# A change to a kernel

A Trainium2 kernel in Tile for eight cores. Each change is traced through the code before it is run; then its result is given, and at the end why.

## The inputs

From the reference program:

~~~python
kernel_name = 'mk_adj_resnorm_d1_adj_r2_177c25'
_drawn_inputs = setup_float32
def setup_float32(seed: int=0):
    np.random.seed(seed)
    _w = jnp.asarray
    def _rec_inputs():
        import jax
        import jax.numpy as jnp
        _gk = jax.random.key(0)
        x = -0.0002928 + 1 * jax.random.normal(jax.random.fold_in(_gk, 1), (4096, 256), jnp.float32)
        _a = jax.random.bernoulli(jax.random.fold_in(_gk, 2), 0.000976562, (4096, 4096))
        _a = jnp.logical_or(_a, jnp.eye(4096, dtype=bool))
        _af = _a.astype(jnp.float32)
        adj = _af
        return (x, adj)
    x, adj = _rec_inputs()
    def _L0_gnn_setup():
        import jax, jax.numpy as jnp
        import numpy as np
        N = 4096
        F_IN = 256
        F_OUT = 256
        DENSITY = 0.01
        key = jax.random.key(0)
        k_x, k_adj, k_w, k_b = jax.random.split(key, 4)
        input_features = jax.random.normal(k_x, (N, F_IN), dtype=jnp.float32)
        adj = (jax.random.uniform(k_adj, (N, N)) < DENSITY).astype(jnp.float32)
        idx = jnp.arange(N)
        adj = adj.at[idx, idx].set(1.0)
        W = jax.random.normal(k_w, (F_IN, F_OUT), dtype=jnp.float32) / np.sqrt(F_IN)
        b = jax.random.normal(k_b, (F_OUT,), dtype=jnp.float32) * 0.01
        return {'input_features': input_features, 'adj': adj, 'W': W, 'b': b}
    _L0_gnn_all = _L0_gnn_setup()
    _L0_gnn_in = {k: v for k, v in _L0_gnn_all.items() if k in ('W', 'b')}
    del _L0_gnn_all
    return {'x': x, 'adj': adj, 'L0_gnn_W': _L0_gnn_in['W'], 'L0_gnn_b': _L0_gnn_in['b']}
def setup_float32(seed=0):
    import zlib
    import numpy as np
    out = dict(_drawn_inputs(seed))
    spreads = {}
    factors = {'L0_gnn_b': 5.607}
    for name, (base, spread) in spreads.items():
        noise = np.random.default_rng([zlib.crc32(name.encode()), seed]).standard_normal(out[name].shape)
        drawn = base * np.exp(spread * noise) if base else spread * noise
        out[name] = jnp.asarray(drawn.astype(out[name].dtype))
    for name, factor in factors.items():
        out[name] = (out[name] * factor).astype(out[name].dtype)
    return out
def setup_inputs():
    return {k: jnp.asarray(v).astype(jnp.bfloat16) for k, v in setup_float32(0).items()}
~~~

## The kernel

This version passes the check below.

~~~python
import contextlib
import ml_dtypes
import numpy as np
import concourse.bass as bass
from concourse import mybir
from concourse.libnrt import (
    PhysicalAddress,
    get_dma_mask_from_physical,
    logical_to_physical_core_id,
)
BF16 = mybir.dt.bfloat16
F32 = mybir.dt.float32
U32 = mybir.dt.uint32
ALU = mybir.AluOpType
ACTF = mybir.ActivationFunctionType
AX = mybir.AxisListType
ENG = mybir.EngineType
N, F = 4096, 256
ROWS = N // 8
XW = 2 * F + 2
YW = F + 2
YP = 384
def input_shard_spec():
    return {"adj": (("hbm", "core_a"), "core_b")}
def _phys(arm, rank):
    return logical_to_physical_core_id(
        arm.logical - arm.logical % 8 + rank, arm.node_id_4, trn_type="TRN2"
    )
def _target(arm, rank):
    phys = _phys(arm, rank)
    pa = PhysicalAddress.from_phys(phys)
    return dict(
        pid=pa.pnc,
        routing_id=pa.rid,
        dma_engine_mask=get_dma_mask_from_physical(arm.pa.phys, phys),
    )
def _incs(arm, rank):
    return bin(get_dma_mask_from_physical(_phys(arm, rank), arm.pa.phys)).count("1")
def _slot(rank):
    return 4 * ((rank // 2) % 2) + 2 * (rank % 2) + rank // 4
PARTS = [(1, 4), (4, 8)]
def _part(slot):
    return [lo <= slot < hi for lo, hi in PARTS].index(True)
def kernel(tc, ins, outs):
    nc = tc.nc
    x, adj = ins["x"], ins["adj"]
    W, b = ins["L0_gnn_W"], ins["L0_gnn_b"]
    out = outs[0]
    cst = np.zeros((128, 256), np.float32)
    msk = np.zeros((128, 6), np.float32)
    cst[:, :128] = np.eye(128)
    for i in range(128):
        for j in range(4):
            cst[32 * j + (i % 64) // 2, 128 + i] = 1.0
        msk[i, 2 * (i // 64) + i % 2] = 1.0
        msk[i, 4 + i % 2] = 1.0
    cst_dram = nc.inline_tensor(cst.astype(ml_dtypes.bfloat16), name="cst_c")
    msk_dram = nc.inline_tensor(msk, name="msk_c")
    km_np = np.zeros((2, 128, 2), np.float32)
    km_np[0, :, 0] = 1.0
    km_np[1, :, 1] = 1.0
    km_dram = nc.inline_tensor(km_np, name="km_c")
    with (
        tc.sbuf_pool(name="sb", bufs=1) as sb,
        tc.sbuf_pool(name="jk", bufs=2) as jk,
        tc.psum_pool(name="ps", bufs=1) as psp,
    ):
        U = [(wh, r, s) for s in range(2) for r in range(2) for wh in range(2)]
        X, B, AT = {}, {}, {}
        for s in range(2):
            X[s] = sb.tile([128, 4, XW], BF16, name=f"X{s}")
        for u in U:
            B[u] = [sb.tile([128, 4, 256], BF16, name="B%d%d%d%d" % (*u, h)) for h in range(2)]
            if u not in U[2:4]:
                AT[u] = sb.tile([128, 4, 256], U32, name="AT%d%d%d" % u)
        ATP = sb.tile([128, 2, 4, 256], U32, name="ATP")
        AT[U[2]], AT[U[3]] = ATP[:, 0], ATP[:, 1]
        def tl(nm, shape, dt=F32):
            return sb.tile(shape, dt, name=nm)
        cs = tl("cs", [128, 256])
        csb = tl("csb", [128, 256], BF16)
        msk_t = tl("msk", [128, 6])
        ident, spread, idb = cs[:, 0:128], cs[:, 128:256], csb[:, 0:128]
        smask, par = msk_t[:, 0:4], msk_t[:, 4:6]
        km = tl("km", [128, 2])
        qsel = tl("qsel", [128, 4], BF16)
        xres = [tl(f"xres{r}", [128, 2, F], BF16) for r in range(2)]
        Wt = tl("Wt", [128, 3, F], BF16)
        wz = tl("wz", [128, 512], BF16)
        eps = tl("eps", [128, 1])
        warm = tl("warm", [128, 1])
        gate = tl("gate", [1, 2])
        pd = tl("pd", [128, 3, 8])
        pd2 = tl("pd2", [128, 2, 2, 8])
        pdT = tl("pdT", [128, 32])
        pdr = tl("pdr", [128, 32])
        pdrT = tl("pdrT", [128, 32])
        pdm = tl("pdm", [128, 2, 4, 4])
        dg0 = tl("dg0", [128, 2])
        dg1 = tl("dg1", [128, 2])
        dg = [dg0, dg1]
        dsb = tl("dsb", [128, 128])
        fold4 = tl("fold4", [128, 4, 256], BF16)
        fold2 = tl("fold2", [128, 2, 256], BF16)
        fold1 = tl("fold1", [128, 256], BF16)
        halves = [tl(f"half{h}", [128, 2, 256], BF16) for h in range(2)]
        dTs = tl("dTs", [16, 128])
        drv = tl("drv", [128, 128])
        epsd = [tl(f"epsd{r}", [128, 2]) for r in range(2)]
        rdeg = [tl(f"rdeg{r}", [128, 2]) for r in range(2)]
        psend = [tl(f"psend{m}", [128, YW], BF16) for m in range(4)]
        prx = [tl(f"prx{m}", [128, YW], BF16) for m in range(4)]
        ybf = [tl(f"ybf{m}", [128, YP], BF16) for m in range(4)]
        gath = [tl(f"gath{m}", [128, 8, F], BF16) for m in range(4)]
        yo = [tl(f"yo{m}", [128, F], BF16)[:] if m < 3 else gath[m][:, 0] for m in range(4)]
        nc.vector.memset(wz[:], 0.0)
        for s in range(2):
            nc.vector.memset(X[s][:, :, 0 : XW : XW - 1], 1.0)
        nc.vector.memset(eps[:], 1e-5)
        nc.vector.memset(qsel[:], 0.0)
        for q in range(4):
            nc.vector.memset(qsel[32 * q : 32 * q + 32, q : q + 1], 1.0)
        nc.vector.memset(dsb[:], 0.0)
        nc.vector.memset(drv[:], 0.0)
        for m in range(4):
            nc.vector.memset(ybf[m][:, YW:YP], 0.0)
        nc.vector.memset(Wt[:, 2, :], 0.0)
        kv = (nc.vector.partition_id() // 2) % 2
        nc.vector.memset(gate[:, bass.ds(kv, 1)], 0.0)
        ctx = contextlib.ExitStack()
        with ctx:
            ctx.enter_context(
                tc.manual_schedule(
                    engines={ENG.PE, ENG.DVE, ENG.Activation, ENG.Pool, ENG.SP}
                )
            )
            rows = adj[:, :].rearrange(
                "(v r h i) (q s w) -> v r s h q i w", v=2, r=2, h=2, i=128, q=4, s=2
            )
            av = {(v, 0): rows[v][0] for v in range(2)}
            def load_a(u, hs=(0, 1)):
                wh, r, s = u
                for h in hs:
                    nc.sync.dma_start(out=B[u][h][:], in_=av[wh, r][s][h])
            def half_x(pid):
                return x[bass.ds(((pid // 2) % 2) * 2048, 2048), :].rearrange(
                    "(q s t c e) f -> s q c t (e f)", q=4, s=2, t=4, c=32, e=2
                )
            def load_xt(s, t, eng, xh):
                eng.dma_start(out=X[s][:, t, 1 : 2 * F + 1], in_=xh[s][:, :, t, :])
            load_a(U[0])
            pa = nc.scalar.partition_id()
            ka = (pa // 2) % 2
            nc.scalar.activation(warm[:], eps[:], ACTF.Abs_reciprocal_sqrt, bias=eps[:, 0:1])
            xa = half_x(pa)
            load_xt(0, 0, nc.scalar, xa)
            load_xt(0, 2, nc.scalar, xa)
            pg = nc.gpsimd.partition_id()
            xg = half_x(pg)
            load_xt(0, 1, nc.gpsimd, xg)
            cc = ctx.enter_context(
                tc.collective(
                    replica_groups=[list(range(8))],
                    shared_outs=[pdr[:], drv[:]] + [t[:] for t in prx + gath],
                    sems=15,
                )
            )
            pid = nc.sync.partition_id()
            nc.sync.dma_start(
                out=km[:],
                in_=km_dram[bass.ds((pid // 2) % 2, 1), :, :].rearrange("o p c -> (o p) c"),
            )
            load_a(U[1])
            xs = half_x(pid)
            load_xt(0, 3, nc.sync, xs)
            k = (pid // 2) % 2
            is0 = pid == 0
            for wh in range(2):
                off = (1 - k) * ROWS if wh == 0 else k * ROWS
                av[wh, 1] = adj[bass.ds(off + 256, 256), :].rearrange(
                    "(h i) (q s w) -> s h q i w", h=2, i=128, q=4, s=2
                )
            load_a(U[2])
            load_a(U[3])
            load_xt(1, 0, nc.sync, xs)
            load_a(U[4], (0,))
            load_xt(1, 1, nc.sync, xs)
            load_xt(1, 2, nc.sync, xs)
            load_xt(1, 3, nc.sync, xs)
            load_a(U[4], (1,))
            load_a(U[5])
            load_a(U[6])
            load_a(U[7])
            for h in range(0, 128, 32):
                nc.sync.dma_start(out=csb[h : h + 32, :], in_=cst_dram[h : h + 32, :])
            nc.sync.dma_start(out=msk_t[:], in_=msk_dram[:, :])
            bv = b[:].rearrange("(o f) -> o f", o=1)
            wv = W[:, :].rearrange("(h p) f -> p h f", p=128)
            nc.sync.dma_start(out=Wt[1:128, 0:2, :], in_=wv[0:127])
            nc.sync.dma_start(out=Wt[0:1, 1:3, :], in_=wv[127:128])
            nc.sync.dma_start(out=Wt[0:1, 0, :], in_=bv)
            nc.sync.dma_start(out=Wt[1:2, 2, :], in_=bv)
            own = (pid % 2) * 2048 + (pid // 4) * 1024 + k * 512
            def load_rows(r):
                nc.gpsimd.memset(xres[r][0:1, :, 0:1], 0.0)
                for m in range(2):
                    nc.sync.dma_start(
                        out=xres[r][:, m, :], in_=x[bass.ds(own + 256 * r + 128 * m, 128), :]
                    )
            accA = [psp.tile([128, 2, 512], F32, name=f"A{m}") for m in range(2)]
            accB = [
                [psp.tile([128, 512], F32, name=f"B{wh}{m}") for m in range(2)] for wh in range(2)
            ]
            dps = accB[1][1][:, 272 : 272 + 8].rearrange("p (q k) -> p q k", k=2)
            started = set()
            def acc(u, m):
                return accA[m][:, u[0], :] if u[1] == 0 else accB[u[0]][m][:]
            def compare(u, h, t=None):
                v = B[u][h][:].rearrange("p g w -> p (g w)")
                if t is not None:
                    v = B[u][h][:, :, 128 * t : 128 * t + 128]
                nc.vector.tensor_scalar(v, v, 0.0, None, op0=ALU.not_equal)
            def transp(u, h, t0=0, t1=4):
                src = B[u][h][:].rearrange("p g w -> p (g w)").bitcast(U32)
                src = src.rearrange("p (g t c) -> p t g c", g=4, t=4)[:, t0:t1]
                dst = AT[u][:, t0:t1, 128 * h : 128 * h + 128]
                nc.vector.transpose(dst.rearrange("p t (a g) -> p t g a", g=4), src)
            def degact(at, i, g=1):
                v = at.rearrange("p g t i -> p (g t i)").bitcast(BF16)
                v = v.rearrange("p (g t i z) -> p t z g i", g=g, t=4, z=2)
                for t in range(4):
                    for z in range(2):
                        junk = jk.tile([128, 2, 256], BF16, name="junk")
                        n = 2 * t + z
                        nc.scalar.activation(
                            junk[:, 0:g], v[:, t, z], ACTF.Copy, accum_out=pd[:, i, n : n + 1]
                        )
            def degpe(u):
                for kk in range(2):
                    for g in range(8):
                        nc.tensor.matmul(
                            dps[:, :, kk],
                            lhsT=B[u][g // 4][:, g % 4, 128 * kk : 128 * kk + 128],
                            rhs=qsel[:],
                            start=False,
                            stop=(u == U[7] and kk == 1 and g == 7),
                            skip_group_check=True,
                        )
            def fold_rows(u):
                a = fold4[:, 0:2, :]
                nc.gpsimd.tensor_tensor(a, B[u][0][:, 0:2, :], B[u][0][:, 2:4, :], op=ALU.add)
                c = fold4[:, 2:4, :]
                nc.gpsimd.tensor_tensor(c, B[u][1][:, 0:2, :], B[u][1][:, 2:4, :], op=ALU.add)
                nc.gpsimd.tensor_tensor(fold2[:], a, c, op=ALU.add)
                nc.gpsimd.tensor_tensor(fold1[:], fold2[:, 0, :], fold2[:, 1, :], op=ALU.add)
            def fold_half(u, h):
                nc.gpsimd.tensor_tensor(
                    halves[h][:], B[u][h][:, 0:2, :], B[u][h][:, 2:4, :], op=ALU.add
                )
            def degpe_half(h, g2=2):
                for kk in range(2):
                    for g in range(g2):
                        nc.tensor.matmul(
                            dps[:, :, kk],
                            lhsT=halves[h][:, g, 128 * kk : 128 * kk + 128],
                            rhs=qsel[:],
                            start=False,
                            stop=False,
                            skip_group_check=True,
                        )
            def degpe_folded():
                for kk in range(2):
                    nc.tensor.matmul(
                        dps[:, :, kk],
                        lhsT=fold1[:, 128 * kk : 128 * kk + 128],
                        rhs=qsel[:],
                        start=False,
                        stop=False,
                        skip_group_check=True,
                    )
            def mains(u, ms=(0, 1), ts=range(4)):
                wh, r, s = u
                for t in ts:
                    lv = AT[u][:, t, :].bitcast(BF16)
                    lv = lv.rearrange("p (m i z) -> p z m i", m=2, z=2)
                    for z in range(2):
                        for m in ms:
                            st = (wh, r, m) not in started
                            started.add((wh, r, m))
                            nc.tensor.matmul(
                                acc(u, m)[:, z : z + F + 1],
                                lhsT=lv[:, z, m],
                                rhs=X[s][:, t, z * (F + 1) : (z + 1) * (F + 1)],
                                start=st,
                                stop=(s == 1 and t == 3 and z == 1),
                                skip_group_check=True,
                            )
            T = {}
            def tile1(nm, shape, dt=F32):
                T[nm] = sb.tile(shape, dt, name=nm)
                return T[nm]
            done = cc.sems[14]
            def p_send(m):
                for arm in tc.SwitchCoreId([ENG.Pool], n=512):
                    sib = arm.logical % 8 ^ 2
                    cc.remote_dma(
                        prx[m][:], psend[m][:], remote_sem=cc.sems[10 + m],
                        local_sem=done, **_target(arm, sib),
                    )
                    cc.wait_inc(cc.sems[10 + m], _incs(arm, sib), acquire=[prx[m][:]])
            def psend_copy(m):
                r, mm = divmod(m, 2)
                if r == 0:
                    src = accA[mm][:, bass.ds(1 - ka, 1), 0:YW].rearrange("p o f -> p (o f)")
                else:
                    src = accB[0][mm][:, 0:YW]
                nc.scalar.copy(psend[m][:], src)
            def deg0_sum():
                nc.vector.tensor_tensor(pd[:, 0], pd[:, 0], pd[:, 2], op=ALU.add)
            def deg0_mask():
                nc.vector.tensor_tensor(
                    pd2[:].rearrange("p v r n -> p v (r n)"),
                    pd[:, 0:2, :].rearrange("p r n -> p (r n)")[:, None, :].to_broadcast([128, 2, 16]),
                    km[:, :, None].to_broadcast([128, 2, 16]),
                    op=ALU.mult,
                )
            def deg0_flip():
                nc.vector.transpose(pdT[:], pd2[:].rearrange("p v r n -> p (v r n)"))
            def deg0_send():
                inc = cc.remote_dma_broadcast_einops(
                    pdr[:], pdT[:], remote_sem=cc.sems[0], rearrange="R (S n) c -> S (R n) c",
                    local_sem=done,
                )
                cc.wait_inc(cc.sems[0], inc, acquire=[pdr[:]])
            def deg0_fold():
                nc.vector.transpose(pdrT[:], pdr[:])
            def deg0_spread():
                nc.tensor.matmul(
                    T["d0"][:, 0:32], lhsT=spread, rhs=pdrT[:], start=True, stop=True,
                    skip_group_check=True,
                )
            def deg0_pick():
                nc.vector.tensor_tensor(
                    pdm[:],
                    T["d0"][:, 0:32].rearrange("p (a m n) -> p m a n", a=4, m=2),
                    smask[:, None, None, :].to_broadcast([128, 2, 4, 4]),
                    op=ALU.mult,
                )
            def deg0_total():
                nc.vector.reduce_sum(dg0[:], pdm[:].rearrange("p m a n -> p m (a n)"), axis=AX.X)
            def recip(r):
                nc.vector.reciprocal(rdeg[r][:], dg[r][:])
            def scaled_eps(r):
                nc.vector.scalar_tensor_tensor(
                    epsd[r][:], dg[r][:], 1e-5, dg[r][:], op0=ALU.mult, op1=ALU.mult
                )
            def deg1_pack():
                nc.vector.tensor_tensor(
                    dsb[:, 0:16].rearrange("p (q v k) -> p q v k", q=4, v=2),
                    dps[:, :, None, :].to_broadcast([128, 4, 2, 2]),
                    km[:, None, :, None].to_broadcast([128, 4, 2, 2]),
                    op=ALU.mult,
                )
            def deg1_flip():
                nc.tensor.transpose(T["d0"][:, 256:384], dsb[:], ident)
            def deg1_copy():
                nc.scalar.copy(dTs[:], T["d0"][0:16, 256:384])
            def deg1_send():
                inc = cc.remote_dma_broadcast_einops(
                    drv[0:16, :], dTs[:], remote_sem=cc.sems[1], rearrange="R (S n) c -> S (R n) c",
                    local_sem=done,
                )
                cc.wait_inc(cc.sems[1], inc, acquire=[drv[0:16, :]])
            def deg1_sum():
                nc.tensor.matmul(
                    T["d0"][:, 384:386], lhsT=drv[:], rhs=par, start=True, stop=True,
                    skip_group_check=True,
                )
            def deg1_total():
                nc.vector.tensor_copy(dg1[:], T["d0"][:, 384:386])
            def yadd(m):
                r, mm = divmod(m, 2)
                if r == 0:
                    src = accA[mm][:, bass.ds(kv, 1), 0:YW].rearrange("p o f -> p (o f)")
                else:
                    src = accB[1][mm][:, 0:YW]
                nc.vector.tensor_tensor(ybf[m][:, 0:YW], src, prx[m][:], op=ALU.add)
            def pacc(m):
                nc.tensor.matmul(
                    accB[1][m - 2][:, 0:YW], lhsT=idb, rhs=prx[m][:],
                    start=False, stop=True, skip_group_check=True,
                )
            def evict(m):
                nc.scalar.copy(ybf[m][:, 0:YW], accB[1][m - 2][:, 0:YW])
            def flip(m):
                t3 = A2[m % 2][:, 0, 0 : YP // 2].bitcast(BF16)
                for h in range(3):
                    nc.tensor.transpose(
                        t3[:, 128 * h : 128 * h + 128],
                        ybf[m][:, 128 * h : 128 * h + 128],
                        idb,
                    )
                T[f"t{m}"] = t3
            def flip_copy(m, lo=0, hi=YP, eng=None):
                if f"yT{m}" not in T:
                    tile1(f"yT{m}", [128, YP], BF16)
                (eng or nc.scalar.copy)(T[f"yT{m}"][:, lo:hi], T[f"t{m}"][:, lo:hi])
            def unload(m):
                nc.scalar.copy(tile1(f"us{m}", [128, F])[:], T[f"u{m}"])
            def zt(m):
                if m < 2:
                    return A2[m][:, 1, 0:F]
                return T["d0"][:, 0:F] if m == 2 else T["z3"][:, 0:F]
            def scaled_x(m):
                r, mm = divmod(m, 2)
                nc.scalar.activation(
                    tile1(f"xd{m}", [128, F], BF16)[:], xres[m // 2][:, m % 2, :], ACTF.Copy,
                    scale=dg[r][:, mm : mm + 1],
                )
            def add_x(m):
                nc.tensor.matmul(
                    zt(m), lhsT=idb, rhs=T[f"xd{m}"][:], start=True, stop=False,
                    skip_group_check=True,
                )
                T[f"u{m}"] = zt(m)
                T[f"b{m}"] = epsd[m // 2][:, m % 2 : m % 2 + 1]
            def wmul(m):
                for h in range(3):
                    nc.tensor.matmul(
                        zt(m),
                        lhsT=T[f"yT{m}"][:, 128 * h : 128 * h + 128],
                        rhs=Wt[:, h, :],
                        start=(h == 0 and f"u{m}" not in T),
                        stop=(h == 2),
                        skip_group_check=True,
                    )
            def resid(m):
                T[f"u{m}"] = tl(f"u{m}", [128, F])[:]
                T[f"b{m}"] = eps[:, 0:1]
                nc.vector.scalar_tensor_tensor(
                    T[f"u{m}"],
                    zt(m),
                    rdeg[m // 2][:, m % 2 : m % 2 + 1],
                    xres[m // 2][:, m % 2, :],
                    op0=ALU.mult,
                    op1=ALU.add,
                )
            def stats(m):
                nc.vector.bn_stats(tile1(f"st{m}", [128, 6])[:], T[f"u{m}"])
            def aggr(m):
                nc.vector.bn_aggr(tile1(f"mv{m}", [128, 2])[:], T[f"st{m}"][:])
            def rsqrt(m):
                nc.scalar.activation(
                    tile1(f"sd{m}", [128, 1])[:], T[f"mv{m}"][:, 1:2], ACTF.Abs_reciprocal_sqrt,
                    bias=T[f"b{m}"],
                )
            def norm(m):
                nc.vector.tensor_scalar(
                    yo[m],
                    T[f"us{m}"][:] if f"us{m}" in T else T[f"u{m}"],
                    T[f"mv{m}"][:, 0:1],
                    T[f"sd{m}"][:, 0:1],
                    op0=ALU.subtract,
                    op1=ALU.mult,
                )
            def sends():
                for arm in tc.SwitchCoreId([ENG.Pool], n=512):
                    rank = arm.logical % 8
                    tgt = _target(arm, rank ^ 2)
                    tot = 4 * bin(tgt["dma_engine_mask"]).count("1")
                    tot += 2 * nc.gpsimd.remote_dma_broadcast_local_sem_inc
                    srcs = [pdT[:], dTs[:]] + [t[:] for t in psend]
                    if rank == 0:
                        cc.wait_entry_barrier(synchronizes=[t[:, 1:8] for t in gath])
                        for m in range(4):
                            for i, (lo, hi) in enumerate(PARTS):
                                n = sum(_incs(arm, o) for o in range(1, 8) if lo <= _slot(o) < hi)
                                cc.wait_inc(
                                    cc.sems[2 + 2 * m + i], n, acquire=[gath[m][:, lo:hi]]
                                )
                    else:
                        tgt = _target(arm, 0)
                        for m in range(4):
                            cc.remote_dma(
                                gath[m][:, _slot(rank)],
                                yo[m],
                                remote_sem=cc.sems[2 + 2 * m + _part(_slot(rank))],
                                local_sem=done,
                                **tgt,
                            )
                        tot += 4 * bin(tgt["dma_engine_mask"]).count("1")
                        srcs += yo
                    cc.wait_inc(done, tot, acquire_for_writing=srcs, block_collective=True)
            ov = out[:, :].rearrange("(b m p) f -> m p b f", b=8, m=4)
            for _ in range(8):
                nc.tensor.matmul(
                    accB[1][1][:],
                    lhsT=wz[:, 0:128],
                    rhs=wz[:],
                    start=True,
                    stop=True,
                    skip_group_check=True,
                )
            H = [(u, h) for u in U for h in range(2)]
            def step(n):
                if n:
                    compare(*H[n])
                    transp(*H[n - 1], 2, 4)
                transp(*H[n], 0, 2)
            compare(*H[0])
            transp(*H[0], 0, 2)
            transp(*H[0], 2, 4)
            compare(*H[1])
            transp(*H[1], 0, 2)
            transp(*H[1], 2, 4)
            for t in range(2):
                for m in range(2):
                    mains(U[0], (m,), ts=[t])
            compare(*H[2])
            transp(*H[2], 0, 2)
            transp(*H[2], 2, 4)
            compare(*H[3])
            transp(*H[3], 0, 2)
            for n in range(4, 9):
                step(n)
            mains(U[0], ts=[2])
            mains(U[1], (0,), ts=[0, 1, 2])
            mains(U[0], ts=[3])
            mains(U[1], (0,), ts=[3])
            mains(U[1], (1,))
            for u in U[2:4]:
                for h in range(2):
                    mains(u, (h,))
            for i in range(2):
                degact(AT[U[i]][:, None, :, :], i)
            degact(ATP[:], 2, 2)
            transp(*H[8], 2, 4)
            compare(*H[9])
            transp(*H[9], 0, 2)
            compare(*H[10])
            transp(*H[9], 2, 4)
            compare(*H[11])
            mains(U[4], (0,))
            mains(U[4], (1,))
            fold_rows(U[4])
            transp(*H[10])
            transp(*H[11])
            degpe(U[5])
            mains(U[5], (0,))
            compare(U[6], 0)
            fold_half(U[6], 0)
            mains(U[5], (1,), ts=[0])
            transp(U[6], 0)
            mains(U[5], (1,), ts=[1])
            deg0_sum()
            compare(U[6], 1)
            mains(U[5], (1,), ts=[2])
            deg0_mask()
            psend_copy(0)
            p_send(0)
            mains(U[5], (1,), ts=[3])
            compare(U[7], 1)
            deg0_flip()
            compare(U[7], 0)
            psend_copy(1)
            degpe_folded()
            degpe_half(0)
            mains(U[6], (0,), ts=[0, 1, 2])
            transp(U[6], 1)
            mains(U[6], (0,), ts=[3])
            deg0_send()
            degpe(U[7])
            nc.scalar.copy(cs[:], csb[:])
            yadd(0)
            p_send(1)
            load_rows(0)
            fold_half(U[6], 1)
            psend_copy(2)
            T["d0"] = psp.tile([128, 512], F32, name="B00")[:]
            deg0_fold()
            mains(U[6], (1,), ts=[0])
            yadd(1)
            transp(U[7], 0)
            A2 = [psp.tile([128, 2, 512], F32, name=f"A{m}") for m in range(2)]
            flip(0)
            deg0_spread()
            degpe_half(1)
            deg0_pick()
            mains(U[6], (1,), ts=[1])
            deg1_pack()
            flip(1)
            flip_copy(0)
            mains(U[6], (1,), ts=[2])
            deg1_flip()
            deg0_total()
            flip_copy(1)
            recip(0)
            transp(U[7], 1)
            deg1_copy()
            p_send(2)
            load_rows(1)
            wmul(0)
            wmul(1)
            resid(0)
            deg1_send()
            resid(1)
            mains(U[7], (0,), ts=[0, 1])
            mains(U[6], (1,), ts=[3])
            stats(0)
            mains(U[7], (0,), ts=[2, 3])
            stats(1)
            deg1_sum()
            psend_copy(3)
            T["z3"] = psp.tile([128, 512], F32, name="B01")[:]
            mains(U[7], (1,), ts=[0])
            aggr(0)
            rsqrt(0)
            aggr(1)
            yadd(2)
            deg1_total()
            mains(U[7], (1,), ts=[1])
            flip(2)
            rsqrt(1)
            scaled_x(2)
            mains(U[7], (1,), ts=[2])
            p_send(3)
            norm(0)
            mains(U[7], (1,), ts=[3])
            add_x(2)
            flip_copy(2)
            wmul(2)
            norm(1)
            yadd(3)
            scaled_x(3)
            scaled_eps(1)
            stats(2)
            aggr(2)
            flip(3)
            flip_copy(3)
            add_x(3)
            wmul(3)
            rsqrt(2)
            norm(2)
            stats(3)
            aggr(3)
            rsqrt(3)
            norm(3)
            sends()
            def store(m, i):
                if i is None:
                    nc.sync.dma_start(out=ov[m][:, 0], in_=yo[m], cond=is0)
                    return
                lo, hi = PARTS[i]
                if i == 0 and m == 3:
                    lo = 0
                b = 2 * (lo % 4) + lo // 4
                nc.sync.dma_start(
                    out=ov[m][:, b : b + 2 * (hi - lo) - 1 : 2], in_=gath[m][:, lo:hi], cond=is0
                )
            for m, i in (
                (0, None), (1, None), (0, 0), (1, 0), (0, 1),
                (2, None), (1, 1), (2, 0), (2, 1), (3, 0), (3, 1),
            ):
                store(m, i)
~~~

## The check

Each version is built for the chip and then run in the instruction-level simulator with its race detector on. The run must end, and the outputs must be finite and agree with the reference within bounds. A version can fail by a data race, a semaphore race, a deadlock, NaN or inf, wrong values, a read of memory that it has not written, or a refusal by the build. The simulator fills memory that was never written with NaN and refuses most reads of bytes that still belong to an earlier tile. Tile gives a tile its slot at its first write; tiles of one tag take their slots in the order in which the code first writes them, while other ready work may be reordered; a deadlock over slots is found when the kernel is built.

## Change 1, to the kernel above

~~~diff
--- before.py
+++ after.py
@@ -162,7 +162,7 @@
                 tc.collective(
                     replica_groups=[list(range(8))],
                     shared_outs=[pdr[:], drv[:]] + [t[:] for t in prx + gath],
-                    sems=15,
+                    sems=12,
                 )
             )
             pid = nc.sync.partition_id()
@@ -299,15 +299,15 @@
             def tile1(nm, shape, dt=F32):
                 T[nm] = sb.tile(shape, dt, name=nm)
                 return T[nm]
-            done = cc.sems[14]
+            done = cc.sems[11]
             def p_send(m):
                 for arm in tc.SwitchCoreId([ENG.Pool], n=512):
                     sib = arm.logical % 8 ^ 2
                     cc.remote_dma(
-                        prx[m][:], psend[m][:], remote_sem=cc.sems[10 + m],
+                        prx[m][:], psend[m][:], remote_sem=cc.sems[10],
                         local_sem=done, **_target(arm, sib),
                     )
-                    cc.wait_inc(cc.sems[10 + m], _incs(arm, sib), acquire=[prx[m][:]])
+                    cc.wait_inc(cc.sems[10], _incs(arm, sib), acquire=[prx[m][:]])
             def psend_copy(m):
                 r, mm = divmod(m, 2)
                 if r == 0:
~~~

### Trace

1. The diff by hunk.
   - Hunk 1: the collective reserves 12 semaphores instead of 15.
   - Hunk 2a: `done` moves from `cc.sems[14]` to `cc.sems[11]`.
   - Hunk 2b: `p_send(m)` signals `cc.sems[10]` for every m, where it used `cc.sems[10 + m]`.
   - Hunk 2c: its `wait_inc` uses `cc.sems[10]` too. The buffers `prx[m]` and `psend[m]` stay. No tile, bank or shape changes.

2. Are all indices below 12? `deg0_send` uses 0 and `deg1_send` uses 1. `sends` uses `2 + 2 * m + i`, which is 2, 3 for m=0 and 8, 9 for m=3. The sender's `2 + 2 * m + _part(...)` spans the same 2..9. `p_send` uses 10 and `done` 11. No index is out of range and no two roles collide.

3. Does `done` keep its count? It gets four `p_send` local increments, two broadcast increments, and on nonzero ranks four gather sends. `tot` has `4 * ...count("1")`, `2 * ...local_sem_inc` and another `4 * ...`. One wait at the end of `sends()` takes the sum, so mixed increments cannot meet it early. Renumbering changes nothing here.

4. What does sem 10 carry on one core? Take siblings A = 0 and B = 2, with c = `_incs(arm, sib)`. B's sends m = 0, 1, 2, 3 each raise A's sem 10 by c. A's waits consume c each, so the successive cumulative levels are c, 2c, 3c, 4c. The total is 4c, so no wait starves. The question is whether a wait can be met by increments of a later send.

5. First trip, send 0 against send 1. Pool order is `p_send(0)`, `deg0_send()`, `p_send(1)`. B issues send 1 only after `cc.wait_inc(cc.sems[0], inc, acquire=[pdr[:]])`, which needs A's broadcast. A issues that broadcast on the same Pool stream after its own wait for `prx[0]`. The chain is: A's wait 0, A's broadcast, B's sems[0] wait, B's send 1. This pair closes on `deg0_send`.

6. Middle trip, send 1 against send 2. Pool work between `p_send(1)` and `p_send(2)` is the memset in `load_rows(0)` and `fold_half(U[6], 1)`; both are local. `deg1_send()` comes only after `p_send(2)`. So B runs: issue send 1, wait for A's send 1, issue send 2. A runs: issue send 1, wait for B's send 1 on sem 10.
   Does B's wait order B's send 2 after A's wait? It proves that A's send 1 landed at B. A issued that send before its own wait: `cc.remote_dma(...)` stands ahead of `cc.wait_inc(...)`. B's send 1 to A may therefore still be in flight when B issues send 2.

7. Does other state hold B's send 2 back? It reads `psend[2]`, written by `psend_copy(2)` from `accB[0][0]`, which is local. Its local completion goes to `done`, waited on only in `sends()`. The deg0 exchange lies before send 1 and says nothing of its arrival. No message from A to B is issued after A's wait 1 and consumed before B's send 2.

8. Does a shared DMA path order the two? The Trainium skill's DMA page says that the semaphore write is strongly ordered within one DMA engine, and that nothing orders DMAs across engines. It warns that two DMAs in flight sharing one semaphore let the later one's early completions fill the earlier one's count. With a mask of several engines, A's level 2c can be reached by some increments of send 1 plus some of send 2. Then `acquire=[prx[1][:]]` is granted with part of `prx[1]` missing, and `yadd(1)` reads it. With a mask of one engine the strong write would help; the printed lines take the count from `get_dma_mask_from_physical` and do not show its value. Neither case gives a semaphore ordering between send 2's increment and A's wait 1.

9. Last trip, send 2 against send 3. Pool order is `p_send(2)`, `deg1_send()`, `p_send(3)`. B's wait on sems[1] needs A's broadcast, issued after A's wait for `prx[2]`. This pair closes as the first did.

10. Could it hang instead? The sends precede the waits on both siblings, and the counts sum exactly, so no cycle arises. Values would usually be right, since send 1 usually lands first.

11. Weighing: indices, totals and `done` hold, and two of the three adjacent pairs are fenced by the degree broadcasts. Send 1 and send 2 are unfenced, so the wait for `prx[1]` on `cc.sems[10]` can be met by different increments. The missing order is present on every schedule, so a detector should report it ahead of the possible stale read of `prx[1]`. The forecast is a semaphore race; the remaining doubt is whether the mask and the detector's model order the two sends.

Verdict before the run: it fails with a semaphore race (chance of passing: 14 in 100).

### Result

The version failed with a semaphore race.

~~~text
concourse.bass_interp.WorkerRaceCondition: Worker process crashed during simulation: 6 (exit code 1)
Worker 6 raised bass_rust.SemaphoreRace: DVE (I-16196) waits for semaphore $111 collective_10_88 >= 16, which can be met by core 7 (I-464) (incremented it to 16) and also by core 7 (I-2594) (incremented it to 48): on hardware the wait may pass after either.
~~~

## Trying a fix

The DVE wait for `$111 collective_10_88 >= 16` can be met by core 7's I-464 (to 16) or I-2594 (to 48). At likely 16 per send, that is the wait of `yadd(0)` for `prx[0]`, met by send 0 or send 2. Change 1's `remote_sem=cc.sems[10]` put all four there. Step 5 took the `wait_inc` calls as holding Pool; they only declare counts, so neither they nor the degree broadcasts order a later send after the sibling's receipt. Send 3 is loose likewise. Blocking alone leaves adjacent sends 1 and 2 unfenced, as step 6 shows. One repair is alternating semaphores and Pool waits: B's send m+2 then follows A's send m+1, which follows A's receipt of send m.

~~~diff
--- before.py
+++ after.py
@@ -163,5 +163,5 @@
                     replica_groups=[list(range(8))],
                     shared_outs=[pdr[:], drv[:]] + [t[:] for t in prx + gath],
-                    sems=12,
+                    sems=13,
                 )
             )
@@ -300,13 +300,16 @@
                 T[nm] = sb.tile(shape, dt, name=nm)
                 return T[nm]
-            done = cc.sems[11]
+            done = cc.sems[12]
             def p_send(m):
                 for arm in tc.SwitchCoreId([ENG.Pool], n=512):
                     sib = arm.logical % 8 ^ 2
                     cc.remote_dma(
-                        prx[m][:], psend[m][:], remote_sem=cc.sems[10],
+                        prx[m][:], psend[m][:], remote_sem=cc.sems[10 + m % 2],
                         local_sem=done, **_target(arm, sib),
                     )
-                    cc.wait_inc(cc.sems[10], _incs(arm, sib), acquire=[prx[m][:]])
+                    cc.wait_inc(
+                        cc.sems[10 + m % 2], _incs(arm, sib), acquire=[prx[m][:]],
+                        block_collective=True,
+                    )
             def psend_copy(m):
                 r, mm = divmod(m, 2)
~~~

Sends 0 and 2 share slot 10, sends 1 and 3 slot 11. Every reused slot is raised again only after the increments counted earlier there have been received, which also covers the DVE waits. `done` moves to 12 with its count unchanged; 13 semaphores still save two. Both siblings send before waiting and no awaited send needs later Pool work, so no cycle appears. The remaining risk is how the blocking wait combines with `acquire` inside the switch arms. Chance of passing: 84 in 100.

The patched version passed the check.

The run confirms that alternating slots and Pool waits satisfy the check; it was not run on a chip. The patch cures the fault and keeps part of the sharing: 13 semaphores instead of 12. It gives up Pool's freedom to run on after each `p_send`. `block_collective=True` is needed for m = 0, 1 and 2; after `p_send(3)` no slot is reused, so that wait adds order not needed. Slots and waits were not tested apart.

## Why change 1 failed

From the tools' source: at a `>=` wait, a peer's later increment is safe only if ordered after the wait, or after the increments which that wait counted. A peer's later send had neither order. In the first kernel, `cc.sems[10 + m]` gave each slot one send.

On a chip no damage is shown by the code or message: a wait met too early needs an engine to lag behind later sends, which was not run.

The trace in hindsight. The forecast was right, partly by a wrong mechanism: step 8's shared count is the real rule, but the reported pair is sends 0 and 2, at the wait for `prx[0]`, not `prx[1]`.

Step 5 is false: "B issues send 1 only after `cc.wait_inc(cc.sems[0]"; that call holds nothing on Pool. Step 6 is false: "issue send 1, wait for A's send 1, issue send 2"; Pool does not wait there in the failing version. Step 9 is false: "This pair closes as the first did"; nothing closes it. Step 11 is false: "two of the three adjacent pairs are fenced"; none is fenced by those waits. The patched version makes the `p_send` waits of step 6 real, and the semaphores of sends 0 and 2, and of 1 and 3, can then be shared.

Step 8 left the mask open; the levels in the message fit 16 increments per send.

To carry over. When several remote sends are merged onto one semaphore, find the engine instruction that really waits for each count, and ask what message orders the peer's every later send after that wait or after the increments it counted; a declared `cc.wait_inc` without blocking holds back this core's later uses of the buffers it acquires, and does not by itself hold back a send that follows it on the issuing engine and uses none of those buffers.
